# Attention stage: row peaks turned and stored in two halves per item, with a rebalanced schedule of peak tiles and projections

A Trainium2 kernel in raw Bass, reviewed for correctness before it was run.

## The reference

~~~python
import numpy as np
import jax
import jax.numpy as jnp
def _softmax(x, axis=-1):
    return jax.nn.softmax(x, axis=axis)
def _gelu(x):
    return jax.nn.gelu(x, approximate=True)
def _silu(x):
    return jax.nn.silu(x)
def _sigmoid(x):
    return jax.nn.sigmoid(x)
def _layernorm(x, axis=-1, eps=1e-05):
    m = jnp.mean(x, axis=axis, keepdims=True)
    v = jnp.var(x, axis=axis, keepdims=True)
    return (x - m) / jnp.sqrt(v + eps)
def _scatter_add(tgt, idx, src, axis=0):
    return tgt.at[idx].add(src)
def _segment_sum(src, seg, n):
    return jax.ops.segment_sum(src, seg, n)
kernel_name = 'mk_decoder_preln_d1_seqx_r4_b06325'
def setup_inputs(seed: int=0):
    np.random.seed(seed)
    _w = jnp.asarray
    def _rec_inputs():
        import jax
        import jax.numpy as jnp
        _rk = jax.random.key(seed)
        x = -0.000125 + 0.9999 * jax.random.normal(jax.random.fold_in(_rk, 1), (2, 512, 1024), jnp.float32)
        _lenS = 512 - jax.random.randint(jax.random.fold_in(_rk, 7), (2,), 0, max(1, 512 // 4) + 1, jnp.int32)
        _lenS2 = 1024 - jax.random.randint(jax.random.fold_in(_rk, 8), (2,), 0, max(1, 1024 // 4) + 1, jnp.int32)
        _ctx_4096P = jax.random.normal(jax.random.fold_in(_rk, 11), (2, 16, 1024), jnp.float32)
        _ctx_4096c = jax.random.dirichlet(jax.random.fold_in(_rk, 511), 0.3 * jnp.ones((16,), jnp.float32), (2, 1024))
        _ctx_4096t = jnp.einsum('bsk,bkd->bsd', _ctx_4096c, _ctx_4096P)
        _ctx_4096t = _ctx_4096t * jax.lax.rsqrt(jnp.mean(jnp.square(_ctx_4096t)) + 1e-12) * 0.953939
        ctx_4096 = -5.72187e-05 + 0.999849 * (_ctx_4096t + 0.3 * jax.random.normal(jax.random.fold_in(_rk, 611), (2, 1024, 1024), jnp.float32))
        return (x, ctx_4096)
    x, ctx_4096 = _rec_inputs()
    def _L0_attn_setup():
        import jax, jax.numpy as jnp
        import numpy as np
        HIDDEN = 1024
        N_HEADS = 32
        HEAD_DIM = HIDDEN // N_HEADS
        BATCH = 2
        SEQ = 512
        ROPE_BASE = 10000.0
        def _rope_cos_sin(seq_len, head_dim, dtype):
            inv_freq = 1.0 / ROPE_BASE ** (jnp.arange(0, head_dim, 2, dtype=jnp.float32) / head_dim)
            t = jnp.arange(seq_len, dtype=jnp.float32)
            freqs = t[:, None] * inv_freq[None, :]
            emb = jnp.concatenate([freqs, freqs], axis=-1)
            return (jnp.cos(emb).astype(dtype), jnp.sin(emb).astype(dtype))
        def _rotate_half(x):
            d = x.shape[-1] // 2
            return jnp.concatenate([-x[..., d:], x[..., :d]], axis=-1)
        key = jax.random.key(seed)
        ks = jax.random.split(key, 5)
        s = 1.0 / np.sqrt(HIDDEN)
        return {'hidden_states': jax.random.normal(ks[0], (BATCH, SEQ, HIDDEN), dtype=jnp.float32), 'Wq': jax.random.normal(ks[1], (HIDDEN, HIDDEN), dtype=jnp.float32) * s, 'Wk': jax.random.normal(ks[2], (HIDDEN, HIDDEN), dtype=jnp.float32) * s, 'Wv': jax.random.normal(ks[3], (HIDDEN, HIDDEN), dtype=jnp.float32) * s, 'Wo': jax.random.normal(ks[4], (HIDDEN, HIDDEN), dtype=jnp.float32) * s}
    _L0_attn_all = _L0_attn_setup()
    _L0_attn_in = {k: v for k, v in _L0_attn_all.items() if k in ('Wq', 'Wk', 'Wv', 'Wo')}
    del _L0_attn_all
    def _L0_xattn_setup():
        import jax, jax.numpy as jnp
        import numpy as np
        QMIN = 0.0
        QMAX = 255.0
        def fake_quant(x, scale, zp):
            s = scale.reshape(())
            z = zp.reshape(())
            q = jnp.clip(jnp.round(x / s + z), QMIN, QMAX)
            return (q - z) * s
        key = jax.random.key(seed)
        k1, k2 = jax.random.split(key)
        B, M, K, N = (4, 512, 1024, 1024)
        x1 = jax.random.normal(k1, (B, M, K), dtype=jnp.float32)
        x2 = jax.random.normal(k2, (B, K, N), dtype=jnp.float32)
        x1_scale = jnp.full((1,), 8.0 / 255.0, dtype=jnp.float32)
        x1_zp = jnp.full((1,), 128.0, dtype=jnp.float32)
        x2_scale = jnp.full((1,), 8.0 / 255.0, dtype=jnp.float32)
        x2_zp = jnp.full((1,), 128.0, dtype=jnp.float32)
        return {'x1': x1, 'x2': x2, 'x1_scale': x1_scale, 'x1_zp': x1_zp, 'x2_scale': x2_scale, 'x2_zp': x2_zp}
    _L0_xattn_all = _L0_xattn_setup()
    _L0_xattn_in = {k: v for k, v in _L0_xattn_all.items() if k in ('x1_scale', 'x1_zp', 'x2_scale', 'x2_zp')}
    del _L0_xattn_all
    def _L0_ffn_setup():
        import jax, jax.numpy as jnp
        import numpy as np
        D_MODEL = 1024
        D_HIDDEN = 2752
        RANK = 16
        BATCH, SEQ = (2, 512)
        def _matmul_lora(x, w, a, b, scale=1.0):
            out = jnp.einsum('bsd,hd->bsh', x, w)
            out = out + jnp.einsum('bsr,hr->bsh', jnp.einsum('bsd,rd->bsr', x, a), b) * scale
            return out
        key = jax.random.key(seed)
        ks = jax.random.split(key, 10)
        s = 0.02
        return {'x': jax.random.normal(ks[0], (BATCH, SEQ, D_MODEL), jnp.float32), 'gate_w': jax.random.normal(ks[1], (D_HIDDEN, D_MODEL), jnp.float32) * s, 'up_w': jax.random.normal(ks[2], (D_HIDDEN, D_MODEL), jnp.float32) * s, 'down_w': jax.random.normal(ks[3], (D_MODEL, D_HIDDEN), jnp.float32) * s, 'gate_a': jax.random.normal(ks[4], (RANK, D_MODEL), jnp.float32) * s, 'gate_b': jax.random.normal(ks[5], (D_HIDDEN, RANK), jnp.float32) * s, 'up_a': jax.random.normal(ks[6], (RANK, D_MODEL), jnp.float32) * s, 'up_b': jax.random.normal(ks[7], (D_HIDDEN, RANK), jnp.float32) * s, 'down_a': jax.random.normal(ks[8], (RANK, D_HIDDEN), jnp.float32) * s, 'down_b': jax.random.normal(ks[9], (D_MODEL, RANK), jnp.float32) * s}
    _L0_ffn_all = _L0_ffn_setup()
    _L0_ffn_in = {k: v for k, v in _L0_ffn_all.items() if k in ('gate_w', 'up_w', 'down_w', 'gate_a', 'gate_b', 'up_a', 'up_b', 'down_a', 'down_b')}
    del _L0_ffn_all
    return {'x': x, 'ctx_4096': ctx_4096, 'L0_attn_Wq': _L0_attn_in['Wq'], 'L0_attn_Wk': _L0_attn_in['Wk'], 'L0_attn_Wv': _L0_attn_in['Wv'], 'L0_attn_Wo': _L0_attn_in['Wo'], 'L0_xattn_x1_scale': _L0_xattn_in['x1_scale'], 'L0_xattn_x1_zp': _L0_xattn_in['x1_zp'], 'L0_xattn_x2_scale': _L0_xattn_in['x2_scale'], 'L0_xattn_x2_zp': _L0_xattn_in['x2_zp'], 'L0_ffn_gate_w': _L0_ffn_in['gate_w'], 'L0_ffn_up_w': _L0_ffn_in['up_w'], 'L0_ffn_down_w': _L0_ffn_in['down_w'], 'L0_ffn_gate_a': _L0_ffn_in['gate_a'], 'L0_ffn_gate_b': _L0_ffn_in['gate_b'], 'L0_ffn_up_a': _L0_ffn_in['up_a'], 'L0_ffn_up_b': _L0_ffn_in['up_b'], 'L0_ffn_down_a': _L0_ffn_in['down_a'], 'L0_ffn_down_b': _L0_ffn_in['down_b']}
def reference(x, ctx_4096, L0_attn_Wq, L0_attn_Wk, L0_attn_Wv, L0_attn_Wo, L0_xattn_x1_scale, L0_xattn_x1_zp, L0_xattn_x2_scale, L0_xattn_x2_zp, L0_ffn_gate_w, L0_ffn_up_w, L0_ffn_down_w, L0_ffn_gate_a, L0_ffn_gate_b, L0_ffn_up_a, L0_ffn_up_b, L0_ffn_down_a, L0_ffn_down_b):
    import jax
    import jax.numpy as jnp
    def _L0_attn_ref(hidden_states, Wq, Wk, Wv, Wo):
        import jax, jax.numpy as jnp
        import numpy as np
        HIDDEN = 1024
        N_HEADS = 32
        HEAD_DIM = HIDDEN // N_HEADS
        BATCH = 2
        SEQ = 512
        ROPE_BASE = 10000.0
        def _rope_cos_sin(seq_len, head_dim, dtype):
            inv_freq = 1.0 / ROPE_BASE ** (jnp.arange(0, head_dim, 2, dtype=jnp.float32) / head_dim)
            t = jnp.arange(seq_len, dtype=jnp.float32)
            freqs = t[:, None] * inv_freq[None, :]
            emb = jnp.concatenate([freqs, freqs], axis=-1)
            return (jnp.cos(emb).astype(dtype), jnp.sin(emb).astype(dtype))
        def _rotate_half(x):
            d = x.shape[-1] // 2
            return jnp.concatenate([-x[..., d:], x[..., :d]], axis=-1)
        b, s, _ = hidden_states.shape
        q = hidden_states @ Wq.T
        k = hidden_states @ Wk.T
        v = hidden_states @ Wv.T
        q = q.reshape(b, s, N_HEADS, HEAD_DIM).transpose(0, 2, 1, 3)
        k = k.reshape(b, s, N_HEADS, HEAD_DIM).transpose(0, 2, 1, 3)
        v = v.reshape(b, s, N_HEADS, HEAD_DIM).transpose(0, 2, 1, 3)
        cos, sin = _rope_cos_sin(s, HEAD_DIM, hidden_states.dtype)
        cos = cos[None, None]
        sin = sin[None, None]
        q = q * cos + _rotate_half(q) * sin
        k = k * cos + _rotate_half(k) * sin
        scores = jnp.einsum('bhqd,bhkd->bhqk', q, k) / np.sqrt(HEAD_DIM).astype(np.float32)
        attn = jax.nn.softmax(scores, axis=-1)
        out = jnp.einsum('bhqk,bhkd->bhqd', attn, v)
        out = out.transpose(0, 2, 1, 3).reshape(b, s, HIDDEN)
        return out @ Wo.T
    def _L0_xattn_ref(x1, x2, x1_scale, x1_zp, x2_scale, x2_zp):
        import jax, jax.numpy as jnp
        import numpy as np
        QMIN = 0.0
        QMAX = 255.0
        def fake_quant(x, scale, zp):
            s = scale.reshape(())
            z = zp.reshape(())
            q = jnp.clip(jnp.round(x / s + z), QMIN, QMAX)
            return (q - z) * s
        q1 = fake_quant(x1, x1_scale, x1_zp)
        q2 = fake_quant(x2, x2_scale, x2_zp)
        return jnp.matmul(q1, q2)
    def _L0_ffn_ref(x, gate_w, up_w, down_w, gate_a, gate_b, up_a, up_b, down_a, down_b):
        import jax, jax.numpy as jnp
        import numpy as np
        D_MODEL = 1024
        D_HIDDEN = 2752
        RANK = 16
        BATCH, SEQ = (2, 512)
        def _matmul_lora(x, w, a, b, scale=1.0):
            out = jnp.einsum('bsd,hd->bsh', x, w)
            out = out + jnp.einsum('bsr,hr->bsh', jnp.einsum('bsd,rd->bsr', x, a), b) * scale
            return out
        gate = _matmul_lora(x, gate_w, gate_a, gate_b)
        up = _matmul_lora(x, up_w, up_a, up_b)
        hidden = jax.nn.silu(gate) * up
        out = _matmul_lora(hidden, down_w, down_a, down_b)
        return out
    x = x + _L0_attn_ref(_layernorm(x, axis=-1), L0_attn_Wq, L0_attn_Wk, L0_attn_Wv, L0_attn_Wo)
    x = x + _L0_xattn_ref(_layernorm(x, axis=-1), ctx_4096, L0_xattn_x1_scale, L0_xattn_x1_zp, L0_xattn_x2_scale, L0_xattn_x2_zp)
    x = x + _L0_ffn_ref(_layernorm(x, axis=-1), L0_ffn_gate_w, L0_ffn_up_w, L0_ffn_down_w, L0_ffn_gate_a, L0_ffn_gate_b, L0_ffn_up_a, L0_ffn_up_b, L0_ffn_down_a, L0_ffn_down_b)
    return x
_drawn_inputs = setup_inputs
def setup_inputs(seed=0):
    import zlib
    import numpy as np
    out = dict(_drawn_inputs(seed))
    spreads = {}
    factors = {'L0_ffn_gate_w': 6.767,
     'L0_ffn_up_w': 6.493,
     'L0_ffn_down_w': 6.521,
     'L0_ffn_gate_a': 8.0,
     'L0_ffn_gate_b': 8.0,
     'L0_ffn_up_a': 8.0,
     'L0_ffn_up_b': 8.0,
     'L0_ffn_down_a': 8.0,
     'L0_ffn_down_b': 8.0}
    for name, (base, spread) in spreads.items():
        noise = np.random.default_rng([zlib.crc32(name.encode()), seed]).standard_normal(out[name].shape)
        drawn = base * np.exp(spread * noise) if base else spread * noise
        out[name] = jnp.asarray(drawn.astype(out[name].dtype))
    for name, factor in factors.items():
        out[name] = (out[name] * factor).astype(out[name].dtype)
    return out
~~~

## The kernel before

This version passed the check below.

Parts that the change does not touch are left out, as marked.

~~~python
from contextlib import ExitStack
import numpy as np
import concourse.bass as bass
from concourse import mybir
F32 = mybir.dt.float32
F32R = mybir.dt.float32r
BF16 = mybir.dt.bfloat16
FP16 = mybir.dt.float16
ALU = mybir.AluOpType
ACT = mybir.ActivationFunctionType
AX = mybir.AxisListType
P = 128
BATCH, SEQ, D = 2, 512, 1024
TOK = BATCH * SEQ
NT = TOK // P
NK = D // P
HD = 32
HG = P // HD
NG = D // P
NI = NG * BATCH
KC = SEQ // P
NS = KC * HG
FH = 2752
NM = (FH + P - 1) // P
RANK = 16
EPS = 1e-5
SM_SCALE = float(1.0 / np.sqrt(np.float32(HD)))
P_SHIFT = float(15.0 * np.log(2.0))
PEAKS = (0, 0, 0, 0, 1, 2, 2, 1, 2, 1, 2, 2, 2, 1, 0, 0)
ROT_Q, ROT_K, TURN = 7, 12, 14
ROUND = float(1.5 * 2 ** 23)
QMID = 128.0
QMAX = 255.0
DEBUG = False
def wait(eng, sem, count):
    if not isinstance(count, int) or count > 0:
        eng.wait_ge(sem, count)
def layer_program(nc, x, ctx_in, wqkv, wo, wgu, wdown, gu_a, gu_b, down_a, down_b,
                  quant, cos_in, sin_in, rot_in, ident_in, out, dbg=None):
    inv_dram = nc.dram_tensor("inv_scratch", (NG, HG, TOK), F32, kind="Internal").ap()
    attn_dram, sums_dram = dbg if DEBUG else (
        nc.dram_tensor("attn_scratch", (NG, P, TOK), F32, kind="Internal").ap(),
        nc.dram_tensor("sums_scratch", (NG, HG, TOK), F32, kind="Internal").ap())
    with ExitStack() as whole:
        banks = [whole.enter_context(nc.psum_tensor(f"bank{i}", [P, 512], F32)) for i in range(8)]
        xT_hi = whole.enter_context(nc.sbuf_tensor("xT_hi", [P, NK, TOK], F32R))
        xT_lo = whole.enter_context(nc.sbuf_tensor("xT_lo", [P, NK, TOK], F32R))
        ident = whole.enter_context(nc.sbuf_tensor("ident", [P, P], F32))
        with ExitStack() as stage:
            attention_stage(nc, stage, banks, xT_hi, xT_lo, ident, x, wqkv, cos_in, sin_in,
                            rot_in, ident_in, attn_dram, sums_dram)
        if DEBUG == "A":
            return
        xres = whole.enter_context(nc.sbuf_tensor("xres", [P, NT, D], F32))
        with ExitStack() as both:
            shared = {
                "q1T": both.enter_context(nc.sbuf_tensor("q1T", [P, NK, TOK], BF16)),
                "q2": both.enter_context(nc.sbuf_tensor("q2", [P, BATCH * NK, D], BF16)),
                "scal": both.enter_context(nc.sbuf_tensor("scal", [P, 10], F32)),
                "rowsum": both.enter_context(nc.sbuf_tensor("rowsum", [P, NT], F32)),
            }
            with ExitStack() as stage:
                output_stage(nc, stage, banks, xT_hi, xT_lo, ident, xres, shared, x, ctx_in, wo, quant,
                             attn_dram, sums_dram, inv_dram)
            with ExitStack() as stage:
                context_stage(nc, stage, banks, xT_hi, xT_lo, ident, xres, shared)
        with ExitStack() as stage:
            ffn_stage(nc, stage, banks, xT_hi, xT_lo, xres, wgu, wdown, gu_a, gu_b, down_a, down_b, out)
def attention_stage(nc, ctx, banks, xT_hi, xT_lo, ident, x, wqkv, cos_in, sin_in, rot_in,
                    ident_in, attn_dram, sums_dram):
    def sb(name, shape, dt):
        return ctx.enter_context(nc.sbuf_tensor(name, shape, dt))
    def sem(name):
        return ctx.enter_context(nc.semaphore(name))
    PJ0, PJ1, RT, SM, ST0, ST1, OUT, SUM = banks
    ST = [ST0, ST1]
    def PJ(p, w):
# ... lines 78 to 86 left out
    r_hi = sb("r_hi", [P, 2, SEQ], F32R)
    r_lo = sb("r_lo", [P, 2, SEQ], F32R)
    t_cos = sb("t_cos", [P, 2, SEQ], F32)
    t_sin = sb("t_sin", [P, 2, SEQ], F32)
    q_st = [sb(f"q_st{p}", [P, HG, SEQ], F32R) for p in range(2)]
    k_st = [sb(f"k_st{p}", [P, HG, SEQ], F32R) for p in range(2)]
    KR = 3 * HD
    v_f = sb("v_f", [P, SEQ], F32)
    v_rest = sb("v_rest", [P, SEQ], F32)
    v_part = [[sb(f"v_part{p}{c}", [P, SEQ], BF16) for c in range(3)] for p in range(2)]
    p_f = sb("p_f", [P, 2, HG, SEQ], F32)
    p_hi = sb("p_hi", [P, 2, HG, SEQ], FP16)
    p_lo = sb("p_lo", [P, 2, HG, SEQ], FP16)
    shift = sb("shift", [P, 1], F32)
    peak = sb("peak", [P, NS], F32)
    neg_peak = sb("neg_peak", [NS, P], F32R)
    o_out = sb("o_out", [P, SEQ], F32)
    s_out = sb("s_out", [P, SEQ], F32)
    stats = sb("stats", [P, NT, 2, 6], F32)
    mv = sb("mv", [P, NT, 2], F32)
    var = sb("var", [P, NT], F32)
    dev = sb("dev", [P, NT], F32)
    rstd = sb("rstd", [P, NT], F32)
    newt = sb("newt", [P, NT], F32)
    def x_tile(t, h):
        if t < 4:
            return p_f[:, t // 2, 2 * (t % 2) + h, :]
        buf = (p_hi, p_hi, p_lo, p_lo)[t - 4]
        return buf[:, t % 2, 2 * h:2 * h + 2, :].rearrange("p a c -> p (a c)").bitcast(F32)
    consts_in = sem("consts_in")
    x_in = [sem(f"x_in{t}") for t in range(NT)]
# ... lines 118 to 134 left out
    rot_done = sem("rot_done")
    rope_sin = sem("rope_sin")
    rope_sum = sem("rope_sum")
    head_hi = sem("head_hi")
    head_lo = sem("head_lo")
    q_stacked = sem("q_stacked")
    k_stacked = sem("k_stacked")
    v_out = sem("v_out")
    v_turned = sem("v_turned")
    v_split = sem("v_split")
    v_used = sem("v_used")
    peak_mm = sem("peak_mm")
    peak_red = sem("peak_red")
    peak_turned = sem("peak_turned")
    peak_neg = sem("peak_neg")
    peak_row = sem("peak_row")
    score_done = sem("score_done")
    exp_done = sem("exp_done")
    low_done = sem("low_done")
    low_pool = sem("low_pool")
    av_done = sem("av_done")
    o_evac = sem("o_evac")
    o_stored = sem("o_stored")
    def run_steps(eng, step):
        step(-2, 0, 0, False, False, False, True, True)
        step(-1, 1, 0, False, False, True, True, True)
        step(0, 0, 1, False, True, True, True, True)
        with eng.Fori(0, NG - 3) as m:
            step(2 * m + 1, 1, m + 1, True, True, True, True, True)
            step(2 * m + 2, 0, m + 2, True, True, True, True, True)
        step(NI - 5, 1, NG - 2, True, True, True, True, True)
# ... lines 166 to 172 left out
    def _(sp):
        sp.dma_start(ident[:, :], ident_in).then_inc(consts_in, 16)
        for t in range(NT):
            for h in range(2):
# ... lines 177 to 183 left out
        def stack(n, src_hi_first, dst, w, done):
            for r, part in enumerate((r_hi, r_hi, r_lo) if src_hi_first else (r_hi, r_lo, r_hi)):
                sp.dma_start(dst[r * HD:(r + 1) * HD, :, :].bitcast(F32),
                             part[:, w, :].bitcast(F32)).then_inc(done, 16)
        def step(n, par, g, tail, back, peaks, proj, refill):
            if peaks:
                used, made = NS * n, 2 * n + 3
                wait(sp, score_done, used)
                wait(sp, head_hi, made)
                wait(sp, head_lo, made)
                stack(n + 1, True, q_st[1 - par], 0, q_stacked)
                wait(sp, head_hi, 2 * n + 4)
                wait(sp, head_lo, 2 * n + 4)
                stack(n + 1, False, k_st[1 - par], 1, k_stacked)
            if tail:
                sp.wait_ge(o_evac, n)
                gp, bp = (g - 1, 0) if par else (g - 2, 1)
                sp.dma_start(attn_dram[bass.ds(gp, 1), :, bp * SEQ:(bp + 1) * SEQ].rearrange(
                    "a p t -> (a p) t"), o_out[:, :]).then_inc(o_stored, 16)
                sp.dma_start(sums_dram[bass.ds(gp, 1), :, bp * SEQ:(bp + 1) * SEQ].rearrange(
                    "a p t -> (a p) t"), s_out[0:P:HD, :]).then_inc(o_stored, 16)
            if refill and par == 0:
                for w in range(3):
                    sp.wait_ge(hi_made, 3 * g + w + 1)
                    sp.wait_ge(lo_made, 3 * g + w + 1)
                    sp.dma_start(raw[:, w, :, :], wqkv[bass.ds(g + 1, 1), w].rearrange(
                        "a p k o -> (a p) k o")).then_inc(raw_in[w], 16)
            if peaks:
                wait(sp, peak_neg, n + 2)
                sp.dma_start(q_st[1 - par][KR:KR + 1, :, :].bitcast(F32).rearrange(
                    "p j (t c) -> p (j t) c", c=P), neg_peak[:, :].bitcast(F32)).then_inc(peak_row, 16)
        run_steps(sp, step)
        sp.wait_ge(o_stored, 2 * 16 * NI)
    @block.tensor
    def _(pe):
        pe.wait_ge(consts_in, 16 * 4)
        for t in range(NT):
            pe.wait_ge(ln_x, t + 1)
            for h in range(2):
                if t > 0:
                    pe.wait_ge(ln_lo, 2 * (t - 1) + h + 1)
                for c in range(4):
                    last = pe.transpose(ST[h][:, c * P:(c + 1) * P],
                                        x_tile(t, h)[:, c * P:(c + 1) * P],
                                        ident[:, :])
                last.then_inc(ln_tr, 1)
        pe.wait_ge(ln_lo, 2 * NT)
        pe.wait_ge(rot_ready, 1)
        pe.wait_ge(ones_ready, 1)
        def project(g, w, p, lo, hi):
            for c in range(lo, hi):
                k, part = c // 3, c % 3
                last = pe.matmul(PJ(p, w)[:, :], (w_lo if part == 1 else w_hi)[:, w, k, :],
                                 (xT_lo if part == 2 else xT_hi)[:, k, p * SEQ:(p + 1) * SEQ],
                                 start=(c == 0), stop=(c == 3 * NK - 1))
            if hi == 3 * NK:
                last.then_inc(proj_done, 1)
        def project_range(n, g, par, lo, hi):
            for w in range(3):
                a, b = max(lo, 24 * w), min(hi, 24 * (w + 1))
                if a >= b:
                    continue
                if a == 24 * w:
                    pe.wait_ge(hi_made, 3 * g + w + 1)
                    pe.wait_ge(lo_made, 3 * g + w + 1)
                    if w == 0:
                        wait(pe, rope_cos, 2 * (n + 2))
                    elif w == 1:
                        wait(pe, v_out, n + 2)
                    else:
                        wait(pe, rope_cos, 2 * (n + 2) + 1)
                project(g, w, par, a - 24 * w, b - 24 * w)
        def rotate(n, w):
            wait(pe, rope_hi, 2 * n + w + 1)
            wait(pe, rope_lo, 2 * n + w + 1)
            if w == 0:
                wait(pe, v_used, n)
            else:
                wait(pe, rope_sin, 2 * n + 1)
            pe.matmul(RT[:, :], rot[:, :], r_hi[:, w, :], start=True, stop=False)
            pe.matmul(RT[:, :], rot[:, :], r_lo[:, w, :], start=False, stop=True).then_inc(rot_done, 1)
        def attend(n, par, kc):
            wait(pe, low_done, 3 * KC * n + 3 * (kc + 1))
            wait(pe, low_pool, KC * n + kc + 1)
            if kc == 0:
                wait(pe, v_split, n + 1)
                wait(pe, o_evac, n)
            passes = [(OUT, v_part[par][0], p_hi), (OUT, v_part[par][1], p_hi), (OUT, v_part[par][2], p_hi),
                      (OUT, v_part[par][0], p_lo), (OUT, v_part[par][1], p_lo),
                      (SUM, None, p_hi), (SUM, None, p_lo)]
            for i, (dst, v, p) in enumerate(passes):
                for j in range(HG):
                    lhs = ones[:, :] if v is None else v[:, kc * P + j * HD:kc * P + (j + 1) * HD]
                    last = pe.matmul(dst[j * HD:(j + 1) * HD, :], lhs, p[:, kc % 2, j, :],
                                     start=(kc == 0 and i in (0, 5)), stop=(kc == KC - 1 and i in (4, 6)))
            last.then_inc(av_done, 1)
        def peak_tile(n, par, u):
            if u == 0:
                wait(pe, q_stacked, 48 * (n + 1))
                wait(pe, k_stacked, 48 * (n + 1))
            wait(pe, peak_red, NS * n + u)
            j, t = u // KC, u % KC
            pe.matmul(SM[:, :], q_st[par][0:KR, j, t * P:(t + 1) * P], k_st[par][0:KR, j, :],
                      start=True, stop=True).then_inc(peak_mm, 1)
        def step(n, par, g, tail, back, peaks, proj, refill):
            u = 0
            for s in range(NS):
                kc, j = s // HG, s % HG
                if back:
                    if s == 0:
                        wait(pe, peak_row, 16 * (n + 1))
                    wait(pe, exp_done, NS * n + s - 1)
                    pe.matmul(ST[j % 2][:, :], k_st[par][0:KR + 1, j, kc * P:(kc + 1) * P],
                              q_st[par][0:KR + 1, j, :], start=True, stop=True).then_inc(score_done, 1)
                if tail and s == 2:
                    attend(n - 1, 1 - par, KC - 1)
                lo, mid, hi = 72 * s // NS, (72 * s + 36) // NS, 72 * (s + 1) // NS
                if peaks and PEAKS[s] > 0:
                    peak_tile(n + 1, 1 - par, u)
                    u += 1
                if back and s in (6, 10, 14):
                    attend(n, par, (s - 6) // 4)
                if proj:
                    project_range(n, g, par, lo, mid)
                if peaks and PEAKS[s] > 1:
                    peak_tile(n + 1, 1 - par, u)
                    u += 1
                if proj:
                    project_range(n, g, par, mid, hi)
                if peaks and s == 1:
                    wait(pe, v_out, n + 2)
                    wait(pe, peak_neg, n + 1)
                    wait(pe, rope_sin, 2 * (n + 2))
                    for c in range(KC):
                        last = pe.transpose(RT[:, c * P:(c + 1) * P], v_f[:, c * P:(c + 1) * P], ident[:, :])
                    last.then_inc(v_turned, 1)
                if proj and s == ROT_Q:
                    rotate(n + 2, 0)
                if proj and s == ROT_K:
                    rotate(n + 2, 1)
                if peaks and s == TURN:
                    wait(pe, peak_red, NS * (n + 2))
                    if proj:
                        wait(pe, rope_sin, 2 * (n + 3))
                    else:
                        wait(pe, v_used, n + 2)
                    pe.transpose(RT[0:NS, 0:P], peak[:, :], ident[:, :]).then_inc(peak_turned, 1)
        run_steps(pe, step)
    @block.scalar
    def _(act):
        for t in range(NT):
            if t % 4 == 0:
                act.wait_ge(ln_var, t // 4 + 1)
                nc.scalar.activation(dev[:, t:t + 4], var[:, t:t + 4], ACT.Sqrt).then_inc(ln_dev, 1)
            for h in range(2):
                act.wait_ge(ln_tr, 2 * t + h + 1)
                nc.scalar.activation(xT_hi[:, 4 * h:4 * h + 4, t * P:(t + 1) * P],
                                     ST[h][:, :].rearrange("p (k t) -> p k t", k=4), ACT.Copy).then_inc(ln_hi, 1)
        act.wait_ge(consts_in, 16 * 4)
        nc.scalar.activation(rot[:, :], rot_f[:, :], ACT.Copy).then_inc(rot_ready, 1)
        def weight_hi(g, w):
            act.wait_ge(raw_in[w], 16 * (g + 1))
            wait(act, proj_done, 6 * g + w - 2)
            nc.scalar.activation(w_hi[:, w, :, :], raw[:, w, :, :], ACT.Copy).then_inc(hi_made, 1)
        for w in range(3):
            weight_hi(0, w)
        def rope_high(n, par, w):
            wait(act, proj_done, 3 * n + w + 1)
            wait(act, q_stacked if w == 0 else k_stacked, 48 * n)
            nc.scalar.activation(r_hi[:, w, :], PJ(par, w)[:, :], ACT.Copy).then_inc(rope_hi, 1)
        def exps(n, s):
            kc, j = s // HG, s % HG
            wait(act, score_done, NS * n + s + 1)
            if j == 0:
                wait(act, av_done, KC * n + kc - 1)
                wait(act, low_done, 3 * (KC * n + kc - 1))
                wait(act, low_pool, KC * n + kc - 1)
            src = ST[j % 2][:, :]
            nc.scalar.activation(p_hi[:, kc % 2, j, :], src, ACT.Exp, scale=SM_SCALE, bias=shift[:, 0:1])
            nc.scalar.activation(p_f[:, kc % 2, j, :], src, ACT.Exp, scale=SM_SCALE,
                                 bias=shift[:, 0:1]).then_inc(exp_done, 1)
        def step(n, par, g, tail, back, peaks, proj, refill):
            for s in range(NS):
                if back:
                    exps(n, s)
                if peaks and s == 0:
                    wait(act, proj_done, 3 * (n + 1) + 3)
                    wait(act, v_turned, n + 1)
                    nc.scalar.activation(v_f[:, :], PJ(1 - par, 2)[:, :], ACT.Copy).then_inc(v_out, 1)
                if tail and s == 3:
                    wait(act, av_done, KC * n)
                    wait(act, o_stored, 32 * (n - 1))
                    nc.scalar.activation(o_out[:, :], OUT[:, :], ACT.Copy)
                    nc.scalar.activation(s_out[:, :], SUM[:, :], ACT.Copy).then_inc(o_evac, 1)
                if proj and s == 5:
                    rope_high(n + 2, par, 0)
                if proj and s == 10:
                    rope_high(n + 2, par, 1)
                if refill and par == 1 and s in (7, 12):
                    weight_hi(g + 1, (s - 7) // 5)
                if proj and par == 0 and s == 2 and not (isinstance(n, int) and n == -2):
                    weight_hi(g, 2)
                if peaks and s == TURN:
                    wait(act, peak_turned, n + 2)
                    wait(act, peak_row, 16 * (n + 1))
                    nc.scalar.activation(neg_peak[:, :], RT[0:NS, 0:P], ACT.Copy, scale=-1.0).then_inc(peak_neg, 1)
        run_steps(act, step)
    @block.gpsimd
    def _(pool):
        def weights(g, w):
            pool.wait_ge(hi_made, 3 * g + w + 1)
            nc.gpsimd.tensor_tensor(w_lo[:, w, :, :], raw[:, w, :, :], w_hi[:, w, :, :].bitcast(F32),
                                    ALU.subtract).then_inc(lo_made, 1)
        for w in range(3):
            weights(0, w)
        def head(n, w):
            wait(pool, rope_sin, 2 * n + w + 1)
            nc.gpsimd.tensor_tensor(r_hi[:, w, :], t_cos[:, w, :], t_sin[:, w, :], ALU.add).then_inc(head_hi, 1)
            wait(pool, head_hi, 2 * n + w + 1)
            nc.gpsimd.tensor_tensor(t_cos[:, w, :], t_cos[:, w, :], t_sin[:, w, :], ALU.add).then_inc(rope_sum, 1)
            wait(pool, rope_sum, 2 * n + w + 1)
            nc.gpsimd.tensor_tensor(r_lo[:, w, :], t_cos[:, w, :], r_hi[:, w, :].bitcast(F32),
                                    ALU.subtract).then_inc(head_lo, 1)
        def low(n, kc):
            wait(pool, exp_done, NS * n + HG * kc + 1)
            nc.gpsimd.tensor_tensor(p_lo[:, kc % 2, 0, :], p_f[:, kc % 2, 0, :], p_hi[:, kc % 2, 0, :],
                                    ALU.subtract).then_inc(low_pool, 1)
        def step(n, par, g, tail, back, peaks, proj, refill):
            if back:
                low(n, 0)
            if proj and par == 0 and not (isinstance(n, int) and n == -2):
                weights(g, 2)
            if back:
# ... lines 417 to 419 left out
            if back:
                low(n, 2)
            if refill and par == 1:
                weights(g + 1, 0)
            if back:
                low(n, 3)
            if proj:
                head(n + 2, 1)
            if refill and par == 1:
                weights(g + 1, 1)
        run_steps(pool, step)
    @block.vector
    def _(dve):
# ... lines 433 to 438 left out
        for p in range(2):
            nc.vector.memset(k_st[p][KR:KR + 1, :, :].bitcast(F32), 1.0)
        nc.vector.memset(ones[:, :], 1.0).then_inc(ones_ready, 1)
        for half in range(2):
# ... lines 443 to 479 left out
        def rope_end(n, w):
            wait(dve, rot_done, 2 * n + w + 1)
            nc.vector.tensor_tensor(t_sin[:, w, :], RT[:, :], sin_t[:, :], ALU.mult).then_inc(rope_sin, 1)
        def split_v(n, par):
            wait(dve, v_turned, n + 1)
            wait(dve, av_done, KC * (n - 1))
            v1, v2, v3 = v_part[par]
            nc.vector.tensor_copy(v1[:, :], RT[:, :]).then_inc(v_seq, 1)
            wait(dve, v_seq, 2 * n + 1)
            nc.vector.tensor_tensor(v_rest[:, :], RT[:, :], v1[:, :], ALU.subtract).then_inc(v_used, 1)
            wait(dve, v_used, n + 1)
            nc.vector.tensor_copy(v2[:, :], v_rest[:, :]).then_inc(v_seq, 1)
            wait(dve, v_seq, 2 * n + 2)
            nc.vector.tensor_tensor(v3[:, :], v_rest[:, :], v2[:, :], ALU.subtract).then_inc(v_split, 1)
        def low(n, s):
            kc, j = s // HG, s % HG
            wait(dve, exp_done, NS * n + s + 1)
            nc.vector.tensor_tensor(p_lo[:, kc % 2, j, :], p_f[:, kc % 2, j, :], p_hi[:, kc % 2, j, :],
                                    ALU.subtract).then_inc(low_done, 1)
        def reduce_peak(n, u):
            if u == 0:
                wait(dve, peak_turned, n)
            wait(dve, peak_mm, NS * n + u + 1)
            nc.vector.tensor_reduce(peak[:, u:u + 1], SM[:, :], AX.X, ALU.max).then_inc(peak_red, 1)
        def step(n, par, g, tail, back, peaks, proj, refill):
            u = 0
            for s in range(NS):
                if tail and s == 0:
                    low(n - 1, NS - 1)
                if back and (s - 1) % HG and s > 0:
                    low(n, s - 1)
                if peaks and s == 2:
                    split_v(n + 1, 1 - par)
                for _ in range(PEAKS[s] if peaks else 0):
                    reduce_peak(n + 1, u)
                    u += 1
                if proj and s == 6:
                    rope_start(n + 2, par, 0)
                if proj and s == ROT_Q:
                    rope_end(n + 2, 0)
                if proj and s == 11:
                    rope_start(n + 2, par, 1)
                if proj and s == ROT_K:
                    rope_end(n + 2, 1)
        run_steps(dve, step)
# ... lines 525 to 531 left out
def output_stage(nc, ctx, banks, wo_hi, wo_lo, ident, xres, shared, x, ctx_in, wo, quant,
                 attn_dram, sums_dram, inv_dram):
    def sb(name, shape, dt):
        return ctx.enter_context(nc.sbuf_tensor(name, shape, dt))
    def sem(name):
        return ctx.enter_context(nc.semaphore(name))
    q1T, q2, scal, rowsum = shared["q1T"], shared["q2"], shared["scal"], shared["rowsum"]
    WB = [[banks[0], banks[1]], [banks[2], banks[3]]]
    TB = banks[4]
    NC = BATCH * NK
# ... lines 542 to 585 left out
    LINKS = 12
# ... lines 587 to 629 left out
    def _(pe):
# ... lines 631 to 639 left out
        def step(t, par):
# ... lines 641 to 643 left out
            for h in range(2):
                for c in range(3 * NK):
                    k, part = c // 3, c % 3
                    last = pe.matmul(WB[par][h][:, :], (at_lo if part == 2 else at_hi)[:, par, k, :],
                                     (wo_lo if part == 1 else wo_hi)[:, k, h * 512:(h + 1) * 512],
                                     start=(c == 0), stop=(c == 3 * NK - 1))
                last.then_inc(wo_done, 1)
            if not isinstance(t, int) or t >= 1:
                turn_codes(t - 1)
        run_tiles(step)(pe)
        turn_codes(NT - 1)
    @block.scalar
    def _(act):
        nc.scalar.activation(ident_b[:, :], ident[:, :], ACT.Copy).then_inc(idb_ready, 1)
        act.wait_ge(scal_ready, 1)
        for k in range(NK):
            act.wait_ge(wo_in[k % 2], 16 * (k // 2 + 1))
            nc.scalar.activation(wo_hi[:, k, :], wo_raw[:, k % 2, :], ACT.Copy).then_inc(wo_hi_made, 1)
        def turned_out(t):
            wait(act, code_turned, t + 1)
            nc.scalar.activation(q1T[:, :, bass.ds(t * P, P)], TB[:, :].bitcast(BF16).rearrange(
                "p (k t) -> p k t", k=NK), ACT.Copy).then_inc(code_out, 1)
        def at_high(t, par):
            wait(act, at_scaled, t + 1)
            wait(act, wo_done, 2 * (t - 1))
            nc.scalar.activation(at_hi[:, par, :, :], at_raw[:, par, :, :], ACT.Copy).then_inc(at_hi_made, 1)
        def step(t, par):
            at_high(t, par)
            for i in range(2):
                c = 2 * t + i
                wait(act, c_in[i], 16 * (t + 1))
                nc.scalar.activation(c_raw[:, i, :], c_raw[:, i, :], ACT.Identity, scale=R2,
                                     bias=Z2).then_inc(c_scaled, 1)
            wait(act, ln_var, t + 1)
            nc.scalar.activation(dev[:, :], var[:, :], ACT.Sqrt).then_inc(ln_dev, 1)
            if not isinstance(t, int) or t >= 1:
                turned_out(t - 1)
        run_tiles(step)(act)
        turned_out(NT - 1)
    @block.gpsimd
    def _(pool):
# ... lines 685 to 688 left out
        def step(t, par):
            if isinstance(t, int):
                pool.wait_ge(at_in[par], 80)
            else:
                pool.wait_ge(at_in[par], (t - par) * 40 + 80)
            nc.gpsimd.tensor_tensor(at_raw[:, par, :, :], at_raw[:, par, :, :], at_inv[:, par, :, :],
# ... lines 695 to 755 left out
def context_stage(nc, ctx, banks, xT_hi, xT_lo, ident, xres, shared):
    def sb(name, shape, dt):
        return ctx.enter_context(nc.sbuf_tensor(name, shape, dt))
    def sem(name):
        return ctx.enter_context(nc.semaphore(name))
    q1T, q2, scal, rowsum = shared["q1T"], shared["q2"], shared["scal"], shared["rowsum"]
    S1, Z1, S2, Z2, R1, R2, D1, D2, S12, KDD = (scal[:, i:i + 1] for i in range(10))
    XB = [banks[0], banks[1]]
    TB = [banks[2], banks[3]]
    CB = banks[4:8]
# ... lines 766 to 798 left out
    def _(pe):
# ... lines 800 to 806 left out
        def turn(t):
            wait(pe, normed, t + 1)
            for h in range(2):
                wait(pe, lo_out, 2 * (t - 1) + h + 1)
                for c in range(4):
                    last = pe.transpose(TB[h][:, c * P:(c + 1) * P],
                                        xn[:, (4 * h + c) * P:(4 * h + c + 1) * P], ident[:, :])
                last.then_inc(turned, 1)
        def step(t, b):
            for h in range(2):
# ... lines 817 to 821 left out
                last.then_inc(prod_done, 1)
            if not isinstance(t, int) or t > 0:
                turn(t - 1)
        run_tiles(pe, step)
        turn(NT - 1)
    @block.scalar
    def _(act):
        def high(t):
            for h in range(2):
                wait(act, turned, 2 * t + h + 1)
                nc.scalar.activation(xT_hi[:, 4 * h:4 * h + 4, bass.ds(t * P, P)],
                                     TB[h][:, :].rearrange("p (k t) -> p k t", k=4), ACT.Copy).then_inc(hi_out, 1)
        def step(t, b):
            wait(act, ln_var, t + 1)
            nc.scalar.activation(dev[:, :], var[:, :], ACT.Sqrt).then_inc(ln_dev, 1)
            if not isinstance(t, int) or t > 0:
                high(t - 1)
        run_tiles(act, step)
        high(NT - 1)
    @block.vector
    def _(dve):
# ... lines 843 to 861 left out
        def step(t, b):
# ... lines 863 to 882 left out
            nc.vector.tensor_copy(newt[:, :], var[:, :]).then_inc(ln_var, 1)
            if not isinstance(t, int) or t > 0:
                low(t - 1)
            newton_rsqrt(nc.vector, link_t, ln_var, ln_dev, t + 1, var[:, :], dev[:, :], rstd[:, :], newt[:, :])
# ... lines 887 to 891 left out
def ffn_stage(nc, ctx, banks, xT_hi, xT_lo, xres, wgu, wdown, gu_a, gu_b, down_a, down_b, out):
    def sb(name, shape, dt):
        return ctx.enter_context(nc.sbuf_tensor(name, shape, dt))
    def sem(name):
        return ctx.enter_context(nc.semaphore(name))
    R3 = 3 * 2 * RANK
    GU = [[banks[0], banks[1]], [banks[2], banks[3]]]
    DB = banks[4:7]
    LB = banks[7]
    NJ = NM // 2
# ... lines 902 to 954 left out
    def _(sp):
        sp.dma_start(a_raw, gu_a).then_inc(a_in, 16)
        sp.dma_start(db_raw, down_b).then_inc(a_in, 16)
        def step(j):
# ... lines 959 to 969 left out
            for c in range(2):
                if isinstance(j, int):
                    sp.wait_ge(a_lo_made if c == 0 else db_made, 1 if c == 0 else 2)
                wait(sp, d_lo_made, 2 * (j - 1) + c + 1)
                sp.dma_start(d_raw[:, c, :], wdown[bass.ds(2 * j + c, 1)].rearrange(
# ... lines 975 to 981 left out
    def _(pe):
        pe.wait_ge(a_lo_made, 1)
        for th in range(2):
            for c in range(3 * NK):
                k, part = c // 3, c % 3
                last = pe.matmul(GU[th][0][0:R3, :], (a_lo if part == 1 else a_hi)[:, k, :],
                                 (xT_lo if part == 2 else xT_hi)[:, k, th * 512:(th + 1) * 512],
                                 start=(c == 0), stop=(c == 3 * NK - 1))
            last.then_inc(t_done, 1)
        pe.wait_ge(t_lo, 2)
        def step(j):
            for blk in range(2):
# ... lines 994 to 997 left out
                for h in range(2):
# ... lines 999 to 1001 left out
                    for m in range(2):
                        i = 2 * blk + m
                        wait(pe, g_lo_made, 4 * j + i + 1)
                        if i == 0 and h == 0:
                            wait(pe, b_lo_made, j + 1)
                        u = 4 * j + 2 * blk + h
                        wait(pe, hid_done, u - 1)
                        dst = GU[h][m][:, :]
                        for c in range(3 * NK):
                            k, part = c // 3, c % 3
                            pe.matmul(dst, (g_lo if part == 1 else g_hi)[:, i, k, :],
                                      (xT_lo if part == 2 else xT_hi)[:, k, h * 512:(h + 1) * 512],
                                      start=(c == 0), stop=False)
                        pe.matmul(dst, b_st[:, i, :], t_st[:, h * 512:(h + 1) * 512],
                                  start=False, stop=True).then_inc(gu_done, 1)
            for t in range(NT):
# ... lines 1018 to 1021 left out
                for oh in range(2):
# ... lines 1023 to 1025 left out
                    for c in range(6):
                        blk, part = c // 3, c % 3
                        last = pe.matmul(dst, (h_lo if part == 2 else h_hi)[:, blk, t * P:(t + 1) * P],
                                         (d_lo if part == 1 else d_hi)[:, blk, oh * 512:(oh + 1) * 512],
                                         start=(c == 0), stop=(c == 5))
                    last.then_inc(down_done, 1)
        run_groups(pe, step)
    @block.scalar
    def _(act):
        act.wait_ge(a_in, 32)
        nc.scalar.activation(a_hi, a_raw, ACT.Copy).then_inc(a_hi_made, 1)
        nc.scalar.activation(db_st[:, :], db_raw, ACT.Copy).then_inc(db_made, 1)
        for th in range(2):
            act.wait_ge(t_done, th + 1)
            nc.scalar.activation(t_st[:, th * 512:(th + 1) * 512], GU[th][0][0:R3, :], ACT.Copy).then_inc(t_hi, 1)
        def weights(j, i):
            wait(act, g_in[i], 16 * (j + 1))
            wait(act, gu_done, 8 * (j - 1) + 4 * (i // 2) + 4)
            nc.scalar.activation(g_hi[:, i, :, :], g_raw[:, i, :, :], ACT.Copy).then_inc(g_hi_made, 1)
        def factors(j):
            wait(act, b_in, 32 * (j + 1))
            wait(act, gu_done, 8 * j)
            nc.scalar.activation(b_st[:, :, :], b_raw[:, :, :], ACT.Copy).then_inc(b_hi_made, 1)
            wait(act, dw_done, 4 * j)
            nc.scalar.activation(da_st[:, :, :], da_raw[:, :, :], ACT.Copy).then_inc(da_hi_made, 1)
        def down_high(j, c):
            wait(act, dw_added, 4 * j + 2 * c + 2)
            wait(act, down_done, 2 * NT * j)
            nc.scalar.activation(d_hi[:, c, :], d_raw[:, c, :], ACT.Copy).then_inc(d_hi_made, 1)
        def unit(j, u):
            blk, h = u // 2, u % 2
# ... lines 1057 to 1060 left out
            wait(act, down_done, 2 * NT * (j - 1) + NT * (h + 1))
            nc.scalar.activation(h_hi[:, blk, h * 512:(h + 1) * 512], sil[:, h, :], ACT.Copy).then_inc(h_hi_made, 1)
        factors(0)
        for i in range(4):
            weights(0, i)
        def step(j, more=True):
            for u in range(4):
# ... lines 1068 to 1070 left out
                if u == 3:
                    down_high(j, 1)
                if more and u == 2:
                    weights(j + 1, 0)
                    weights(j + 1, 1)
# ... lines 1076 to 1084 left out
    def _(pool):
        pool.wait_ge(a_hi_made, 1)
        nc.gpsimd.tensor_tensor(a_lo, a_raw, a_hi.bitcast(F32), ALU.subtract).then_inc(a_lo_made, 1)
        def weights(j, i):
            if i == 3 and isinstance(j, int):
                pool.wait_ge(t_done, 2)
            wait(pool, g_hi_made, 4 * j + i + 1)
# ... lines 1092 to 1102 left out
    def _(dve):
        LO = 2 * 2 * RANK
# ... lines 1105 to 1150 left out
_ORDER = ["x", "ctx", "wqkv", "wo", "wgu", "wdown", "gu_a", "gu_b", "down_a", "down_b", "quant",
          "cos", "sin", "rot", "ident"]
def _arrange(inputs):
    a = {k: np.asarray(v) for k, v in inputs.items()}
# ... lines 1155 to 1199 left out
def kernel(**inputs):
# ... lines 1201 to 1204 left out
    args = [nc.dram_tensor(f"in_{k}", arrays[k].shape, F32, kind="ExternalInput").ap() for k in _ORDER]
    out = nc.dram_tensor("out_0", (TOK, D), F32, kind="ExternalOutput").ap()
# ... lines 1207 to 1210 left out
~~~

## The change

The row maxima that shift the attention scores used to be transposed, negated and stored as one block of sixteen rows at the end of a step, so the next item's first score waited for the whole chain. The change splits this into two halves of eight rows, heads 0–1 and heads 2–3, turned at sub-steps 10 and 15. Each half has its own slice of `neg_peak` and its own DMA semaphore, so the first scores need only the first half. The peak tiles and projection matmuls are spread again over the sixteen sub-steps by the tables `PEAKS` and `PROJ`.

~~~diff
--- before.py
+++ after.py
@@ -25,10 +25,12 @@
 RANK = 16
 EPS = 1e-5
 SM_SCALE = float(1.0 / np.sqrt(np.float32(HD)))
 P_SHIFT = float(15.0 * np.log(2.0))
-PEAKS = (0, 0, 0, 0, 1, 2, 2, 1, 2, 1, 2, 2, 2, 1, 0, 0)
-ROT_Q, ROT_K, TURN = 7, 12, 14
+PEAKS = (0, 0, 0, 0, 1, 1, 2, 2, 1, 2, 2, 1, 2, 1, 1, 0)
+PROJ = (4, 4, 4, 4, 5, 5, 4, 5, 5, 5, 4, 5, 5, 5, 4, 4)
+ROT_Q, ROT_K, TURN = 7, 12, (10, 15)
+HALF = NS // 2
 ROUND = float(1.5 * 2 ** 23)
 QMID = 128.0
 QMAX = 255.0
 DEBUG = False
@@ -98,9 +100,9 @@
     p_hi = sb("p_hi", [P, 2, HG, SEQ], FP16)
     p_lo = sb("p_lo", [P, 2, HG, SEQ], FP16)
     shift = sb("shift", [P, 1], F32)
     peak = sb("peak", [P, NS], F32)
-    neg_peak = sb("neg_peak", [NS, P], F32R)
+    neg_peak = sb("neg_peak", [HALF, 2, P], F32R)
     o_out = sb("o_out", [P, SEQ], F32)
     s_out = sb("s_out", [P, SEQ], F32)
     stats = sb("stats", [P, NT, 2, 6], F32)
     mv = sb("mv", [P, NT, 2], F32)
@@ -146,9 +148,9 @@
     peak_mm = sem("peak_mm")
     peak_red = sem("peak_red")
     peak_turned = sem("peak_turned")
     peak_neg = sem("peak_neg")
-    peak_row = sem("peak_row")
+    peak_row = [sem(f"peak_row{a}") for a in range(2)]
     score_done = sem("score_done")
     exp_done = sem("exp_done")
     low_done = sem("low_done")
     low_pool = sem("low_pool")
@@ -207,12 +209,12 @@
                     sp.wait_ge(hi_made, 3 * g + w + 1)
                     sp.wait_ge(lo_made, 3 * g + w + 1)
                     sp.dma_start(raw[:, w, :, :], wqkv[bass.ds(g + 1, 1), w].rearrange(
                         "a p k o -> (a p) k o")).then_inc(raw_in[w], 16)
-            if peaks:
-                wait(sp, peak_neg, n + 2)
-                sp.dma_start(q_st[1 - par][KR:KR + 1, :, :].bitcast(F32).rearrange(
-                    "p j (t c) -> p (j t) c", c=P), neg_peak[:, :].bitcast(F32)).then_inc(peak_row, 16)
+            for a in range(2 if peaks else 0):
+                wait(sp, peak_neg, 2 * (n + 1) + a + 1)
+                sp.dma_start(q_st[1 - par][KR:KR + 1, 2 * a:2 * a + 2, :].bitcast(F32).rearrange(
+                    "p j (t c) -> p (j t) c", c=P), neg_peak[:, a, :].bitcast(F32)).then_inc(peak_row[a], 16)
         run_steps(sp, step)
         sp.wait_ge(o_stored, 2 * 16 * NI)
     @block.tensor
     def _(pe):
@@ -258,8 +260,9 @@
             wait(pe, rope_lo, 2 * n + w + 1)
             if w == 0:
                 wait(pe, v_used, n)
             else:
+                wait(pe, peak_neg, 2 * (n - 1) + 1)
                 wait(pe, rope_sin, 2 * n + 1)
             pe.matmul(RT[:, :], rot[:, :], r_hi[:, w, :], start=True, stop=False)
             pe.matmul(RT[:, :], rot[:, :], r_lo[:, w, :], start=False, stop=True).then_inc(rot_done, 1)
         def attend(n, par, kc):
@@ -289,16 +292,17 @@
             u = 0
             for s in range(NS):
                 kc, j = s // HG, s % HG
                 if back:
-                    if s == 0:
-                        wait(pe, peak_row, 16 * (n + 1))
+                    if s == 0 or s == 2:
+                        wait(pe, peak_row[s // 2], 16 * (n + 1))
                     wait(pe, exp_done, NS * n + s - 1)
                     pe.matmul(ST[j % 2][:, :], k_st[par][0:KR + 1, j, kc * P:(kc + 1) * P],
                               q_st[par][0:KR + 1, j, :], start=True, stop=True).then_inc(score_done, 1)
                 if tail and s == 2:
                     attend(n - 1, 1 - par, KC - 1)
-                lo, mid, hi = 72 * s // NS, (72 * s + 36) // NS, 72 * (s + 1) // NS
+                lo, hi = sum(PROJ[:s]), sum(PROJ[:s + 1])
+                mid = (lo + hi) // 2
                 if peaks and PEAKS[s] > 0:
                     peak_tile(n + 1, 1 - par, u)
                     u += 1
                 if back and s in (6, 10, 14):
@@ -311,24 +315,27 @@
                 if proj:
                     project_range(n, g, par, mid, hi)
                 if peaks and s == 1:
                     wait(pe, v_out, n + 2)
-                    wait(pe, peak_neg, n + 1)
+                    wait(pe, peak_neg, 2 * (n + 1))
                     wait(pe, rope_sin, 2 * (n + 2))
                     for c in range(KC):
                         last = pe.transpose(RT[:, c * P:(c + 1) * P], v_f[:, c * P:(c + 1) * P], ident[:, :])
                     last.then_inc(v_turned, 1)
                 if proj and s == ROT_Q:
                     rotate(n + 2, 0)
                 if proj and s == ROT_K:
                     rotate(n + 2, 1)
-                if peaks and s == TURN:
-                    wait(pe, peak_red, NS * (n + 2))
+                if peaks and s in TURN:
+                    a = TURN.index(s)
+                    wait(pe, peak_red, NS * (n + 1) + HALF * (a + 1))
                     if proj:
-                        wait(pe, rope_sin, 2 * (n + 3))
+                        wait(pe, rope_sin, 2 * (n + 2) + a + 1)
                     else:
                         wait(pe, v_used, n + 2)
-                    pe.transpose(RT[0:NS, 0:P], peak[:, :], ident[:, :]).then_inc(peak_turned, 1)
+                        wait(pe, peak_neg, 2 * (n + 1) + a)
+                    pe.transpose(RT[0:HALF, 0:P], peak[:, a * HALF:(a + 1) * HALF],
+                                 ident[:, :]).then_inc(peak_turned, 1)
         run_steps(pe, step)
     @block.scalar
     def _(act):
         for t in range(NT):
@@ -382,12 +389,14 @@
                 if refill and par == 1 and s in (7, 12):
                     weight_hi(g + 1, (s - 7) // 5)
                 if proj and par == 0 and s == 2 and not (isinstance(n, int) and n == -2):
                     weight_hi(g, 2)
-                if peaks and s == TURN:
-                    wait(act, peak_turned, n + 2)
-                    wait(act, peak_row, 16 * (n + 1))
-                    nc.scalar.activation(neg_peak[:, :], RT[0:NS, 0:P], ACT.Copy, scale=-1.0).then_inc(peak_neg, 1)
+                if peaks and s in TURN:
+                    a = TURN.index(s)
+                    wait(act, peak_turned, 2 * (n + 1) + a + 1)
+                    wait(act, peak_row[a], 16 * (n + 1))
+                    nc.scalar.activation(neg_peak[:, a, :], RT[0:HALF, 0:P], ACT.Copy,
+                                         scale=-1.0).then_inc(peak_neg, 1)
         run_steps(act, step)
     @block.gpsimd
     def _(pool):
         def weights(g, w):
@@ -496,10 +505,10 @@
             wait(dve, exp_done, NS * n + s + 1)
             nc.vector.tensor_tensor(p_lo[:, kc % 2, j, :], p_f[:, kc % 2, j, :], p_hi[:, kc % 2, j, :],
                                     ALU.subtract).then_inc(low_done, 1)
         def reduce_peak(n, u):
-            if u == 0:
-                wait(dve, peak_turned, n)
+            if u % HALF == 0:
+                wait(dve, peak_turned, 2 * (n - 1) + u // HALF + 1)
             wait(dve, peak_mm, NS * n + u + 1)
             nc.vector.tensor_reduce(peak[:, u:u + 1], SM[:, :], AX.X, ALU.max).then_inc(peak_red, 1)
         def step(n, par, g, tail, back, peaks, proj, refill):
             u = 0
~~~

## The check

The check is the build for the chip, then a run in the instruction-level simulator with its race detector on. The run must end, and the outputs must be finite and agree with the reference within bounds. The ways it can end:

A. it passes
B. a data race: two accesses to the same memory (SBUF, PSUM or DRAM) that nothing orders, a PSUM bank conflict among them
C. a semaphore race: a wait that different increments can meet, or an increment or clear that is not ordered with a wait and can change what the wait sees
D. deadlock or hang: instructions wait on each other for ever, whether the build finds the cycle, the simulator stops, or the run times out
E. NaN or inf turns up in an output or on the way
F. wrong values: finite, but they differ from the reference by more than the check allows
G. a read of memory that was never written or still holds another tile's data, or an access out of bounds
H. the build refuses the kernel: no space, an operand or instruction that the hardware rules do not allow, or a check of the builder such as low-precision accumulation
I. the chip stops the program with an error

## The review, before the run

Step n projects item n+2, takes the peaks of item n+1 and attends item n.

**Bank RT deserves the least trust.** It now has five writers per step, all on the PE.
- s=1, V transposes. They wait `peak_neg, 2 * (n + 1)`, which is both halves of the previous step, and `rope_sin, 2 * (n + 2)`. DVE reads the result and raises `v_used` to n+2.
- s=7, `rotate(n + 2, 0)`. It waits `v_used` n+2. DVE reads and raises `rope_sin` to 2(n+2)+1.
- s=10, half 0. It waits `rope_sin, 2 * (n + 2) + a + 1`, which is exactly that value. ACT reads and raises `peak_neg` to 2(n+1)+1.
- s=12, `rotate(n + 2, 1)`. The added wait `2 * (n - 1) + 1` with n+2 passed in gives 2(n+1)+1, so ACT has finished reading.
- s=15, half 1. It waits `rope_sin` 2(n+2)+2, from the second `rope_end`.

In the step without projection no rotate intervenes. There the added `peak_neg, 2 * (n + 1) + a` orders half 1 after ACT's read of half 0, and `v_used` covers V. In the first step `rotate(0, 1)` computes -1, and `wait` skips it. No conflict on the bank is left.

**`peak` columns.** Half 0 is read at s=10 while DVE writes columns from 8 up, so the bytes are disjoint. Cumulative `PEAKS` is 1, 2, 4, 6, 7, 9, 11, 12, 14, 15, 16 from s=4 on. Eight reductions are therefore issued by s=9, and all sixteen by s=14. For item i, DVE waits `peak_turned` 2i-1 at u=0 and 2i at u=8, so each half was turned before it is overwritten.

**`neg_peak` and `peak_row`.** ACT overwrites slice a only after `peak_row[a]` reaches 16(n+1), so that slice's previous DMA has finished. Each semaphore has one DMA in flight. With a shared one, increments of the two halves could have mixed. PE waits half 0 at s=0 and half 1 at s=2. Those are the first uses of heads 0 and 2, because j equals s there. The next DMA on either semaphore follows a later PE transpose, so no increment can overtake these waits.

**`q_st` row 96.** The half-0 DMA may now overlap peak tiles that read the same tensor. They read partitions `0:KR`, and the DMA writes only partition KR. The old row's readers are covered by `score_done, NS*n` at the head of the SP step.

**Layout.** u = 4j + t, so rows 8a to 8a+7 are heads 2a and 2a+1. That matches `2 * a:2 * a + 2` with `(j t)`. Both sides hold 8 × 128 values, and the transpose fills all that ACT reads.

**Projection table.** `PROJ` sums to 72. The sub-step ends include 21, 26, 45, 49 and 72, so boundary 24 falls at s=5 and 48 at s=10, as before. The ACT calls at s=5, 10, 7 and 12 still follow their matmuls. Each range that crosses a boundary ends at 24 and fires `proj_done`.

**Deadlock.** PE s=10 needs DVE through s=9 and DVE's first reduction of s=10, which need PE through s=9 and its first peak tile of s=10. PE s=12 needs ACT s=10, which needs PE s=10. PE s=2 of the next step needs the half-1 DMA. SP issues that before its next-step waits, once ACT s=15 has run. SP's refill waits depend on ACT s=2 and Pool's `weights`, neither of which needs the row DMAs that SP issues after them in the same step. No cycle appears.

**Space and numerics.** `neg_peak` grows by 512 bytes per partition. The visible and inferred buffers total roughly 201 KiB, below the roughly 208 KiB that the Trainium skill's SBUF page gives as usable. The arithmetic is unchanged, and so is the order of accumulation within each group.

What remains is the code not shown, such as `rope_start` and the last steps of `run_steps`. The change does not touch it.

A 89%, B 3%, C 2%, D 3%, E 0.5%, F 1%, G 0.5%, H 1%, I 0%.

Forecast: A

## The result

The version passed the check.

## An earlier try

An earlier version of this change failed with a semaphore race:

~~~text
SemaphoreRace: SP (I-97) increments semaphore 143:peak_row from 16 to 32 and is not ordered after PE (I-644)'s wait for it >= 16, which can be met by SP (I-95) (incremented it to 16) and also by this update: on hardware the wait may pass after either.
~~~

From that version to this one:

~~~diff
--- before.py
+++ after.py
@@ -143,19 +143,19 @@
     k_stacked = sem("k_stacked")
     v_out = sem("v_out")
     v_turned = sem("v_turned")
     v_split = sem("v_split")
     v_used = sem("v_used")
     peak_mm = sem("peak_mm")
     peak_red = sem("peak_red")
     peak_turned = sem("peak_turned")
     peak_neg = sem("peak_neg")
-    peak_row = sem("peak_row")
+    peak_row = [sem(f"peak_row{a}") for a in range(2)]
     score_done = sem("score_done")
     exp_done = sem("exp_done")
     low_done = sem("low_done")
     low_pool = sem("low_pool")
     av_done = sem("av_done")
     o_evac = sem("o_evac")
     o_stored = sem("o_stored")
     def run_steps(eng, step):
         step(-2, 0, 0, False, False, False, True, True)
@@ -207,19 +207,19 @@
             if refill and par == 0:
                 for w in range(3):
                     sp.wait_ge(hi_made, 3 * g + w + 1)
                     sp.wait_ge(lo_made, 3 * g + w + 1)
                     sp.dma_start(raw[:, w, :, :], wqkv[bass.ds(g + 1, 1), w].rearrange(
                         "a p k o -> (a p) k o")).then_inc(raw_in[w], 16)
             for a in range(2 if peaks else 0):
                 wait(sp, peak_neg, 2 * (n + 1) + a + 1)
                 sp.dma_start(q_st[1 - par][KR:KR + 1, 2 * a:2 * a + 2, :].bitcast(F32).rearrange(
-                    "p j (t c) -> p (j t) c", c=P), neg_peak[:, a, :].bitcast(F32)).then_inc(peak_row, 16)
+                    "p j (t c) -> p (j t) c", c=P), neg_peak[:, a, :].bitcast(F32)).then_inc(peak_row[a], 16)
         run_steps(sp, step)
         sp.wait_ge(o_stored, 2 * 16 * NI)
     @block.tensor
     def _(pe):
         pe.wait_ge(consts_in, 16 * 4)
         for t in range(NT):
             pe.wait_ge(ln_x, t + 1)
             for h in range(2):
                 if t > 0:
@@ -288,19 +288,19 @@
             j, t = u // KC, u % KC
             pe.matmul(SM[:, :], q_st[par][0:KR, j, t * P:(t + 1) * P], k_st[par][0:KR, j, :],
                       start=True, stop=True).then_inc(peak_mm, 1)
         def step(n, par, g, tail, back, peaks, proj, refill):
             u = 0
             for s in range(NS):
                 kc, j = s // HG, s % HG
                 if back:
                     if s == 0 or s == 2:
-                        wait(pe, peak_row, 32 * n + 8 * s + 16)
+                        wait(pe, peak_row[s // 2], 16 * (n + 1))
                     wait(pe, exp_done, NS * n + s - 1)
                     pe.matmul(ST[j % 2][:, :], k_st[par][0:KR + 1, j, kc * P:(kc + 1) * P],
                               q_st[par][0:KR + 1, j, :], start=True, stop=True).then_inc(score_done, 1)
                 if tail and s == 2:
                     attend(n - 1, 1 - par, KC - 1)
                 lo, hi = sum(PROJ[:s]), sum(PROJ[:s + 1])
                 mid = (lo + hi) // 2
                 if peaks and PEAKS[s] > 0:
                     peak_tile(n + 1, 1 - par, u)
@@ -387,19 +387,19 @@
                 if proj and s == 10:
                     rope_high(n + 2, par, 1)
                 if refill and par == 1 and s in (7, 12):
                     weight_hi(g + 1, (s - 7) // 5)
                 if proj and par == 0 and s == 2 and not (isinstance(n, int) and n == -2):
                     weight_hi(g, 2)
                 if peaks and s in TURN:
                     a = TURN.index(s)
                     wait(act, peak_turned, 2 * (n + 1) + a + 1)
-                    wait(act, peak_row, 32 * n + 16 * (a + 1))
+                    wait(act, peak_row[a], 16 * (n + 1))
                     nc.scalar.activation(neg_peak[:, a, :], RT[0:HALF, 0:P], ACT.Copy,
                                          scale=-1.0).then_inc(peak_neg, 1)
         run_steps(act, step)
     @block.gpsimd
     def _(pool):
         def weights(g, w):
             pool.wait_ge(hi_made, 3 * g + w + 1)
             nc.gpsimd.tensor_tensor(w_lo[:, w, :, :], raw[:, w, :, :], w_hi[:, w, :, :].bitcast(F32),
                                     ALU.subtract).then_inc(lo_made, 1)
~~~

## Which parts matter

Each of these was run through the same check:

- the change without its part at lines 315 to 330 (from `wait(pe, peak_neg, n + 1)`) of the kernel before: deadlocked ("DeadlockException: Deadlock detected! / simulate(): machine quiescent with 28 timeline(s) still parked — deadlock: /   core 0 I-2982: parked on SemWait { wait: SyncWait { sync_type: semaphore, id: 141, ant_name: Some("peak_turned"), wait_mode: sem_ge_imm, wait_value: Some(1), wait_reg: None }, receive_overhead_ns: 8 }")
- the change without its part at lines 386 to 501 (from `if peaks and s == TURN:`) of the kernel before: deadlocked ("DeadlockException: Deadlock detected! / simulate(): machine quiescent with 29 timeline(s) still parked — deadlock: /   core 0 I-3039: parked on SemWait { wait: SyncWait { sync_type: semaphore, id: 145, ant_name: Some("score_done"), wait_mode: sem_ge_imm, wait_value: Some(1), wait_reg: None }, receive_overhead_ns: 8 }")

## Why

**The half-row DMAs (earlier try decides).** The two versions differ only in the semaphore for the row DMAs, and that alone turned a semaphore race into a pass.

In the earlier try both halves incremented one `peak_row`. PE's wait was `32 * n + 8 * s + 16`, which equals 16 only at n=0, s=0. SP's first step with `peaks` is step -1. It issues the two halves of item 0, which take the count to 16 and then to 32. SP issues half 1 once `peak_neg` reaches 2, without regard to whether PE has passed its wait for 16. The detector therefore found a wait that either update can meet.

The Trainium skill's "DMA: Bandwidth & Descriptors" page describes the same hazard. A DMA's engines post their increments separately, so two DMAs in flight on one semaphore can reach a count before either has landed.

In the passing version each half has its own `peak_row[a]`. PE waits `peak_row[s // 2], 16 * (n + 1)`. The next increment of `peak_row[0]` is item n+1's DMA. That DMA needs `peak_neg` 2(n+1)+1, which needs ACT at s=10, which needs PE's transpose at s=10. In PE's code that transpose stands after the wait at s=0. Half 1 follows the same chain through s=2 and s=15.

**`neg_peak` reuse.** Before writing slice a, ACT waits `peak_row[a], 16 * (n + 1)`. By then n+1 DMAs of that slice have completed, those of items 0 to n. The same order also follows through PE: from n=0 on, PE passes its own waits for `16 * (n + 1)` at s=0 and s=2 before the transposes at s=10 and s=15 that ACT waits for. A run without ACT's wait is not shown.

**Bank RT.** PE writes it at s=1, 7, 10, 12 and 15.
- The V transposes wait for both halves of the previous step, with `2 * (n + 1)`.
- `rotate(n + 2, 0)` waits for `v_used`.
- Half 0 waits `rope_sin, 2 * (n + 2) + a + 1` with projection, and `v_used, n + 2` without.
- `rotate(n + 2, 1)` waits `peak_neg, 2 * (n - 1) + 1`. Called with n+2, that is 2(n+1)+1, so ACT's read at s=10 is finished.
- Half 1 waits for the second `rope_end`. Without projection it waits `peak_neg, 2 * (n + 1) + a`.

ACT raises `rope_hi` at s=10 before its read of half 0. That count would therefore not replace the `peak_neg` wait in `rotate`. Dropping that wait was not run.

**`peak` columns.** DVE waits `2 * (n - 1) + u // HALF + 1`. For item n this is 2n-1 at u=0 and 2n at u=8, so the old half has been turned before it is overwritten.

**The two runs with a part left out.** `TURN` is now a tuple, so an old test `s == TURN` is never true, and the block under it is not built.

- *PE's part left out.* PE has no peak transpose at s=10. In its code for step -1 it goes on to `rotate(1, 1)` at s=12, which waits for `peak_neg` 1. ACT's block at s=10 of step -1 waits for `peak_turned` 1, the value in the report. No instruction raises `peak_turned`.
- *The ACT and DVE part left out.* ACT never writes `neg_peak` and runs on to `exps(0, 0)` in step 0, which waits for `score_done` 1, as reported. PE's first score stands in its step 0, after `rotate(1, 1)` in step -1. That `rotate` waits for `peak_neg` 1, which nothing raises.

Both are missing producers rather than cycles. They show that the parts belong together, not that each new wait is needed.

**Not settled.** No run removes a single RT wait, changes `PROJ` or `PEAKS`, or measures whether the split saves time.

## On a chip

No run on a chip is shown, and no timing, so whether the earlier first half shortens the step is open. The Trainium skill's ScalarE page reports a measured error of up to 165 ULP for `Exp` over [1, 2) on trn2; nothing shown says whether the simulator's `Exp` has the same error.

## The review in hindsight

The forecast was right. The deciding step was the one on the row DMAs: "With a shared one, increments of the two halves could have mixed." That is the race the earlier try reported. The review then closed the other side as well, noting that the next DMA on either semaphore follows a later PE transpose.

The RT walk was done writer by writer with real counts. It covered the step without projection, where no `rotate` separates the two halves and named the extra `peak_neg` wait that orders half 1 after ACT's read of half 0. PE's `exp_done` wait at s=15 gives the same order through ACT's later exponentials, which the review did not mention. None of the runs tests those waits singly, so that part rests on the lines alone.

One claim was weaker than it looked. The "roughly 201 KiB" of SBUF was given as a total with no sum behind it, so a reader cannot check it. The passing build shows that the buffers fit, not that the figure is right.

## What to carry to other kernels

Either way, check the next trip's DMA on that semaphore too: it is enough that it is ordered after every wait for the current count. Raising the wait counts on one shared semaphore was reported as a race here. When a schedule constant changes from a number to a tuple, check every engine that tests it: an old equality test is silently false, and the instructions under it vanish, leaving their waiters parked.
